# A change to a kernel

A Trainium2 kernel in raw Bass. Each change is traced through the code before it is run; then its result is given, and at the end why.

## The inputs

From the reference program:

~~~python
kernel_name = 'mk_adj_preln_d2_adj_r2_9f16a1'
~~~

The reference program's inputs, by name, type and shape:

~~~text
x: float32 [2048, 512]
adj: float32 [2048, 2048]
L0_gnn_W_seq: float32 [512, 512]
L0_gnn_a1: float32 [32]
L0_gnn_a2: float32 [32]
L0_gnn_W_out: float32 [512, 512]
L0_gnn_b_out: float32 [512]
L1_gnn_W_q: float32 [512, 512]
L1_gnn_b_q: float32 [512]
L1_gnn_W_k: float32 [512, 512]
L1_gnn_b_k: float32 [512]
L1_gnn_W_v: float32 [512, 512]
L1_gnn_b_v: float32 [512]
~~~

## The kernel

This version passes the check below. Parts that the changes do not touch are left out, as marked.

~~~python
from contextlib import ExitStack
import concourse.bass as bass
from concourse import mybir
ALU = mybir.AluOpType
ACT = mybir.ActivationFunctionType
AX_X = mybir.AxisListType.X
F32 = mybir.dt.float32
I32 = mybir.dt.int32
U32 = mybir.dt.uint32
BF16 = mybir.dt.bfloat16
P = 128
N = 2048
D = 512
T = N // P
C = D // P
H = 16
DH = D // H
SX = D + 2 * H
# ... lines 19 to 21 left out
SCALE = float(D) ** -0.5
AR = 4
XR = 6
SG = D + H
TOP = 8
SLOT_TILES = [15, 11, 6, 3, 2, 1, 1, 1]
LONE_RANK = 13 * P + P // 2
# ... lines 29 to 41 stand in the diff
PAD = LONE * P - LN
SIGNS = 12
DX = D + 1
HALF = D // 2 + 1
W2 = 2 * (DH + 1)
SHARED = max(2 * T * 3 * W2 + T * LONE * P, RING * SG + 3 * D)
PAY = TOP + 2 + H
CAPS = [N + 1.0] + [float(P * SLOT_TILES[TOP - 1 - c]) for c in range(1, TOP)]
MASKS = 5 + TOP
NBAD = TOP + 1 + 2 * T + T * TOP
# ... lines 52 to 54 left out
def build(nc, x, adj, w_seq_d, a1_d, a2_d, w_out_d, b_out_d, wq_d, bq_d, wk_d, bk_d, wv_d, bv_d, out):
    ctx = ExitStack()
    with ctx:
        def sb(name, shape, dt=F32, stack=ctx):
            return stack.enter_context(nc.sbuf_tensor(name, shape, dt))
# ... lines 60 to 62 left out
        bank = [psum[:, i, :] for i in range(8)]
# ... lines 64 to 67 left out
        ident = sb("ident", [P, P])
# ... lines 69 to 71 left out
        w_qk = sb("w_qk", [P, C, DX])
        wv_t = sb("wv_t", [P, C, D])
# ... lines 74 to 79 left out
        bias_rows = sb("bias_rows", [P, 3, DX], BF16)
        ones_b = sb("ones_b", [P, P], BF16)
# ... lines 82 to 138 left out
        before = sb("before", [P, P], stack=first)
# ... lines 140 to 158 left out
        with block:
# ... lines 160 to 189 left out
            def _(pool):
# ... lines 191 to 209 left out
                def step(ins):
                    n[0] += 1
                    ins.then_inc(pool_step, 1)
                    pool.wait_ge(pool_step, n[0])
# ... lines 214 to 267 left out
                s1 = seq_all[:, :, D + H:SX]
# ... lines 269 to 368 left out
                def step(ins):
                    n[0] += 1
                    ins.then_inc(dve_step, 1)
                    dve.wait_ge(dve_step, n[0])
# ... lines 373 to 439 left out
            def _(pe):
# ... lines 441 to 493 left out
                pe.matmul(bank[7][:, 0:P], count_b[:, :].to_broadcast([P, P]), before_b[:, :], start=False, stop=True).then_inc(place_mm, 1)
                pe.wait_ge(running, 1)
                pe.wait_ge(hT_done, T)
                pe.transpose(bank[0][0:H, 0:P], max_h[:, :], ident[:, :]).then_inc(max_tr, 1)
# ... lines 498 to 508 left out
def sparse_layers(nc, v):
# ... lines 510 to 516 left out
    with ctx:
        def sb(name, shape, dt=F32, stack=ctx):
            return stack.enter_context(nc.sbuf_tensor("s_" + name, shape, dt))
# ... lines 520 to 523 left out
            def step(ins):
                n[0] += 1
                ins.then_inc(s, 1)
                eng.wait_ge(s, n[0])
            return step
        own = tab[:, :, TOP:TOP + 1]
        s1_rank = tab[:, :, TOP + 2:].bitcast(F32)
        degree = tab[:, :, TOP + 1].bitcast(F32)
        x1 = sb("x1", [P, T, D])
        lone = sb("lone", [P, LONE, D])
        valid = sb("valid", [P, T, TOP])
        pen = sb("pen", [P, T, TOP])
        has = sb("has", [P, T])
        has_not = sb("has_not", [P, T])
# ... lines 538 to 541 left out
        hot_set, s1_mm, s1_copied, prep_step, fac_ready, fac_exp, tot_mm = (
            sem(k) for k in "hot_set s1_mm s1_copied prep_step fac_ready fac_exp tot_mm".split())
        bc_done, sign_done, twos_done, pad_set, r1_done, r2_done, mm_done, evac_done = (
            sem(k) for k in "bc_done sign_done twos_done pad_set r1_done r2_done mm_done evac_done".split())
# ... lines 546 to 555 left out
        ev = x1[:, T // 2:T, :].rearrange("p t n -> p (t n)")[:, 0:H * LONE * W2].rearrange("p (h k w) -> p h k w", h=H, k=LONE)
        rec = sb("rec", [P, H, LONE, 1], stack=lone_ctx)
        at = 0
        late = carve(RING * SG).rearrange("p (s n) -> p s n", n=SG)
        spare = [carve(D) for _ in range(3)]
        assert at <= SHARED
        h_acc = spare[2]
        e = [bout_bc[:, :], u_bias_bc[:, 0:D]]
        early = sb("early", [P, EARLY, SG], stack=lone_ctx)
        sc = sb("sc", [P, NSLOT, H], stack=lone_ctx)
        top = sb("top", [P, T, H], stack=lone_ctx)
        st6, mv2, ve, rs, nm = (sb(k, [P, 2, w], stack=lone_ctx) for k, w in (("st6", 6), ("mv2", 2), ("ve", 1), ("rs", 1), ("nm", 1)))
        flat = w_seq[:, :, :].rearrange("p c n -> p (c n)")
        hid = [flat[:, H * W2:H * W2 + D], flat[:, H * W2 + D:H * W2 + 2 * D], spare[0], spare[1]]
        hidT = hT[:, 0, :]
# ... lines 571 to 590 stand in the diff
        h1_tr, h1T_done, u_done, u_copied, elu_in, summed, lone_done = (
            sem(k) for k in "h1_tr h1T_done u_done u_copied elu_in summed lone_done".split())
        h1_stored = [sem(f"h1_stored{i}") for i in range(2)]
        x_late = [sem(f"x_late{t}") for t in range(T // 2)]
        x1_stored, h_sum_mm = sem("x1_stored"), sem("h_sum_mm")
        z_ready, z_exp, agg_ready, a_tr, aT_done, o_done, o_ready, dot_done, base_ready, sums_ready, weights_ready, none_set = (
            sem(k) for k in "z_ready z_exp agg_ready a_tr aT_done o_done o_ready dot_done base_ready sums_ready weights_ready none_set".split())
        out_stored = [sem(f"out_stored{i}") for i in range(4)]
        z, zq, zp = (hT[:, 1, k * T * TOP:(k + 1) * T * TOP].rearrange("p (t s) -> p t s", t=T) for k in range(3))
        zc, zm, e0, den, z_t = (hT[:, 1, 3 * T * TOP + k * T:3 * T * TOP + (k + 1) * T] for k in range(5))
# ... lines 601 to 603 left out
        hb = [h_t[:, 0, :], h_t[:, 1, :], spare[0], spare[1]]
        o_t = [lone[:, 0, :], lone[:, 1, :], lone[:, 2, :], bv_bc[:, :]]
        aT = [hidT, e[0]]
# ... lines 607 to 609 left out
        PARTS = [(0, 4), (5, 2), (7, 2), (9, 3), (12, 4)]
# ... lines 611 to 625 left out
        with block:
            @block.vector
            def _(dve):
                step = chain(dve, prep_step)
                def split_two(n):
# ... lines 631 to 637 left out
                    dve.tensor_tensor(split[i][:, :, 1, :], split[i][:, :, 0, :], top_half(split[i][:, :, 0, :]),
                                      ALU.subtract).then_inc(r1_done, 1)
# ... lines 640 to 646 left out
                def evacuate(n):
                    i = n % 2
                    dve.wait_ge(mm_done, n + 1)
                    dve.tensor_reduce(ev[:, n, :, :], acc(i)[:, :, 0:3 * W2].rearrange("p b (k w) -> p b w k", k=3),
                                      AX_X, ALU.add).then_inc(evac_done, 1)
# ... lines 652 to 661 left out
                def tables():
                    dve.wait_ge(tab_loaded, 48)
                    step(dve.tensor_tensor(a_fac[:, :, :], s1_rank[:, LONE0:LONE0 + LONE, :],
                                           s2_max[:, :].unsqueeze(1).to_broadcast([P, LONE, H]), ALU.add))
                    step(dve.tensor_scalar(c_fac[:, :, :], a_fac[:, :, :], ALPHA - 1.0, 0.0, ALU.mult, ALU.min))
                    dve.tensor_scalar(a_fac[:, :, :], a_fac[:, :, :], 1.0 - ALPHA, 0.0, ALU.mult, ALU.min).then_inc(fac_ready, 1)
                    step(dve.tensor_tensor(valid[:, :, :], degree.unsqueeze(2).to_broadcast([P, T, TOP]),
                                           slot_no[:, :].unsqueeze(1).to_broadcast([P, T, TOP]), ALU.is_gt))
                    dve.tensor_scalar(pen[:, :, :], valid[:, :, :], 1.0, FAR, ALU.subtract, ALU.mult)
# ... lines 671 to 728 stand in the diff
                    step(dve.bn_aggr(mv2[:, b, :], st6[:, b, :]))
                    if t >= 2:
                        dve.wait_ge(rstd_ready, t - 1)
                    dve.tensor_scalar(ve[:, b, :], mv2[:, b, 1:2], EPS, None, ALU.add).then_inc(var_ready, 1)
                def norm_bias(t):
# ... lines 734 to 737 left out
                    dve.scalar_tensor_tensor(nm[:, b, :], mv2[:, b, 0:1], -1.0, rs[:, b, :], ALU.mult, ALU.mult).then_inc(ln_ready, 1)
                def accumulate(t):
# ... lines 740 to 742 left out
                    else:
                        dve.wait_ge(summed, t)
                        dve.tensor_tensor(h_acc[:, :], h_acc[:, :], h_t[:, t % 2, :], ALU.add).then_inc(summed, 1)
                def lone_rows(k):
# ... lines 747 to 753 left out
                    step(dve.tensor_tensor(up, up, down, ALU.add))
                    if k == 0:
                        step(dve.tensor_scalar(up[:, :, DH:DH + 1], up[:, :, DH:DH + 1], TINY, None, ALU.max))
                    step(dve.reciprocal(rec[:, :, k, :], up[:, :, DH:DH + 1]))
                    dve.tensor_tensor(lone[:, k, :].rearrange("p (h d) -> p h d", d=DH), up[:, :, 0:DH],
                                      rec[:, :, k, :].to_broadcast([P, H, DH]), ALU.mult).then_inc(lone_done, 1)
                    dve.wait_ge(lone_done, k + 1)
                for n in range(1, H):
                    split_two(n)
                    twos(n)
                    evacuate(n - 1)
# ... lines 765 to 780 stand in the diff
                    if 0 <= k - 2 < T:
                        accumulate(k - 2)
                    if k - 1 < T:
# ... lines 784 to 805 stand in the diff
                    t0, n = PARTS[g]
# ... lines 807 to 812 stand in the diff
                    step(dve.tensor_tensor(zz, zz, qq, ALU.add))
                    step(dve.tensor_reduce(m, zz, AX_X, ALU.max))
                    step(dve.tensor_scalar(m, m, NONE, None, ALU.max))
                    dve.tensor_tensor(zz, zz, bc(zm, t0, n), ALU.subtract).then_inc(z_ready, 1)
                def normalise1(g):
                    t0, n = PARTS[g]
                    zz, qq = z[:, t0:t0 + n, :], zq[:, t0:t0 + n, :]
                    d, e_, t_ = (a[:, t0:t0 + n] for a in (den, e0, z_t))
                    dve.wait_ge(z_exp, g + 1)
                    dve.tensor_tensor(t_, e_, others[:, t0:t0 + n], ALU.mult)
# ... lines 823 to 826 left out
                    dve.tensor_tensor(e_, e_, d, ALU.mult).then_inc(weights_ready, 1)
                    step(dve.tensor_tensor(zz, zz, qq, ALU.subtract))
                    step(dve.tensor_tensor(zz, zz, bc(den, t0, n), ALU.mult))
                def aggregate1(t):
                    h = hb[t % 4]
                    dve.wait_ge(base_ready, t + 1)
                    for s in range(SLOTS[t]):
                        last = dve.scalar_tensor_tensor(h, row(FIRST_SLOT[t] + s), z[:, t, s:s + 1], h, ALU.mult, ALU.add)
                        if s < SLOTS[t] - 1:
                            step(last)
                        else:
                            last.then_inc(agg_ready, 1)
                dve.memset(none[:, :], NONE).then_inc(none_set, 1)
# ... lines 840 to 848 stand in the diff
                    aggregate1(t)
                for g in range(1, len(PARTS)):
                    t0, n = PARTS[g]
                    if g > 1:
                        for t in range(PARTS[g - 1][0], t0 - 1):
                            aggregate1(t)
                    scores1(g)
                    if g > 1:
                        aggregate1(t0 - 1)
# ... lines 858 to 861 left out
            def _(act):
                act.wait_ge(s1_mm, 1)
                act.activation(s1t, bank[0][0:3 * H, 0:LN], ACT.Copy).then_inc(s1_copied, 1)
# ... lines 865 to 872 left out
                    last.then_inc(sign_done, 1)
                act.wait_ge(fac_ready, 1)
# ... lines 875 to 895 stand in the diff
                for k in range(T + 1):
                    if k < T:
                        act.wait_ge(hid_tr, k + 1)
# ... lines 899 to 921 stand in the diff
                            act.wait_ge(x1_ready, k - 1)
# ... lines 923 to 933 stand in the diff
                    if SLOTS[t]:
                        act.activation(hb[t % 4], h_sum, ACT.Copy, scale=e0[:, t:t + 1]).then_inc(base_ready, 1)
                    else:
                        act.activation(hb[t % 4], h_sum, ACT.Copy, scale=1.0 / N).then_inc(base_ready, 1)
                def exp_scores1(g):
                    t0, n = PARTS[g]
                    act.wait_ge(z_ready, g + 1)
                    act.activation(z[:, t0:t0 + n, :], z[:, t0:t0 + n, :], ACT.Exp)
                    act.activation(e0[:, t0:t0 + n], zm[:, t0:t0 + n], ACT.Exp, bias=none[:, :], scale=-1.0).then_inc(z_exp, 1)
                    act.wait_ge(weights_ready, g + 1)
                def output(t):
# ... lines 945 to 951 stand in the diff
                    act.wait_ge(h1_stored[i], T // 2 * 16)
                exp_scores1(0)
                base_of(0)
                base_of(1)
                for k in range(T):
# ... lines 957 to 959 left out
                    act.activation(aT[k % 2], bank[k % 2], ACT.Copy).then_inc(aT_done, 1)
                    if k + 2 < T:
                        if k + 2 in first_of:
                            exp_scores1(first_of[k + 2])
# ... lines 964 to 969 stand in the diff
                sp.wait_ge(rec_stored, T * 16)
                ranked = record_dram.rearrange("(t p) c -> p t c", p=P)
                sp.dma_start(tab[:, 0:FULL, :], ranked[:, ORDER[0]:T, :]).then_inc(tab_loaded, 16)
                sp.dma_start(tab[:, FULL:T:2, :], ranked[:, 0:6, :]).then_inc(tab_loaded, 16)
                sp.dma_start(tab[:, FULL + 1:T:2, :], ranked[:, 6:11, :]).then_inc(tab_loaded, 16)
            @block.gpsimd
            def _(pool):
                def scatter(lo, hi):
                    for t in range(lo, hi):
                        pool.indirect_dma_start(record_dram[:, :], bass.IndirectOffsetOnAxis(rank[:, t:t + 1], 0),
                                                tab[:, t, :], None).then_inc(rec_stored, 16)
                def early_x(t):
                    pool.indirect_dma_start(x1[:, t, :], None, x[:, :],
                                            bass.IndirectOffsetOnAxis(own[:, t, :], 0)).then_inc(x_got, 16)
                def early_row(slot):
                    t = max(k for k in range(FULL + 1) if FIRST_SLOT[k] <= slot and SLOTS[k])
                    pool.indirect_dma_start(early[:, slot, :], None, seq_dram[:, :],
                                            bass.IndirectOffsetOnAxis(tab[:, t, slot - FIRST_SLOT[t]:slot - FIRST_SLOT[t] + 1], 0)).then_inc(got[t], 16)
                scatter(0, 5)
                for n in range(H):
                    i = n % 2
                    pool.wait_ge(r1_done, n + 1)
                    pool.tensor_tensor(split[i][:, :, 2, :], split[i][:, :, 1, :], top_half(split[i][:, :, 1, :]),
                                       ALU.subtract).then_inc(r2_done, 1)
# ... lines 994 to 997 left out
                    if n >= 6:
                        for k in range(2 * (n - 6), 2 * (n - 5)):
                            if k < EARLY:
# ... lines 1001 to 1015 stand in the diff
                        pool.wait_ge(h1_done, t - 1)
# ... lines 1017 to 1028 stand in the diff
                def gather1(t):
                    for s in range(SLOTS[t]):
                        pool.indirect_dma_start(row(FIRST_SLOT[t] + s), None, h1_dram[:, :],
                                                bass.IndirectOffsetOnAxis(tab[:, t, s:s + 1], 0)).then_inc(got[t], 16)
                def put(t):
# ... lines 1034 to 1040 stand in the diff
                    pool.wait_ge(h1_stored[i], T // 2 * 16)
                for t in range(9):
                    gather1(t)
# ... lines 1044 to 1050 left out
            def _(pe):
# ... lines 1052 to 1064 left out
                for n in range(H):
# ... lines 1066 to 1071 left out
                    if n >= 2:
                        pe.wait_ge(evac_done, n - 1)
                    for j in range(T):
                        rhs = top_half(split[i][:, j:j + 1, :, :].rearrange("p t k w -> p t (k w)"))
                        for k in range(LONE):
                            last = pe.matmul(acc(i)[:, k, 0:3 * W2], ind[i][:, j, k * P:(k + 1) * P],
# ... lines 1078 to 1088 stand in the diff
                    if k >= 2:
                        pe.wait_ge(x1_ready, k - 1)
                    pe.matmul(bank[2 + k % 2], ones_b[:, :], bias_rows[:, 0, 0:D], start=True, stop=False)
                    for c in range(C):
                        last = pe.matmul(bank[2 + k % 2], hidT[:, c * P:(c + 1) * P], w_out[:, c, :],
                                         start=False, stop=(c == C - 1))
                    last.then_inc(proj_done, 1)
# ... lines 1096 to 1141 stand in the diff
                    else:
                        pe.wait_ge(base_ready, k + 1)
# ... lines 1144 to 1164 stand in the diff
                transposes1(0)
                for k in range(1, T):
                    if k in first_of:
                        products(k - 1)
                        transposes1(k)
# ... lines 1170 to 1175 stand in the diff
    ctx = ExitStack()
    (x, adj, out, bank, ident, ones, seq_all, w_out, w_qk, wv_t, bout_bc, bv_bc, u_bias_bc, s2t_dram,
     h_t, hT) = (v[k] for k in (
        "x adj out bank ident ones seq_all w_out w_qk wv_t bout_bc bv_bc u_bias_bc s2t_dram h_t hT").split())
    with ctx:
# ... lines 1181 to 1185 left out
        h1T = sb("d_h1T", [P, C, N])
# ... lines 1187 to 1192 left out
        hid, xt, y, e = sb("d_hid", [P, D]), sb("d_x", [P, D]), sb("d_y", [P, D]), sb("d_e", [P, D])
# ... lines 1194 to 1206 left out
        hidT_tr, hidT_done, proj_done, y_ready, elu_exp, ln_ready, h1_done, h1_tr, h1T_done, x1_stored, x1_ready = (
            sem(s) for s in "hidT_tr hidT_done proj_done y_ready elu_exp ln_ready h1_done h1_tr h1T_done x1_stored x1_ready".split())
# ... lines 1209 to 1212 left out
        u_done, u_copied, z_done, z_ready, p_done, p_tr, pT_done, agg_done, agg_ready, aT_tr, aT_done, o_done, o_ready = (
            sem(s) for s in "u_done u_copied z_done z_ready p_done p_tr pT_done agg_done agg_ready aT_tr aT_done o_done o_ready".split())
# ... lines 1215 to 1241 left out
        with block:
# ... lines 1243 to 1248 left out
            def _(sp):
                with sp.Fori(0, T) as t:
                    sp.dma_start(adj_t[:, :], adj[bass.ds(t * P, P), :]).then_inc(adj_loaded, 16)
                    sp.dma_start(xt[:, :], x[bass.ds(t * P, P), :]).then_inc(x_loaded, 16)
                    with sp.Fori(0, H) as h:
                        k = t * H + h
                        sp.wait_ge(pv_done, k + 1)
                        sp.dma_start(s2_bc[:, :], s2t_dram[bass.ds(h, 1), :].rearrange("a n -> (a n)").partition_broadcast(P)).then_inc(s2_loaded, 16)
                    sp.wait_ge(h1_done, t + 1)
                    sp.dma_start(x1_dram[bass.ds(t * P, P), :], y[:, :]).then_inc(x1_stored, 16)
# ... lines 1259 to 1261 left out
            def dve_tail(dve, t):
# ... lines 1263 to 1265 left out
                dve.tensor_tensor(y[:, :], bank[4][:, :], bout_bc[:, :], ALU.add).then_inc(tail_step, 1)
                dve.wait_ge(tail_step, at + 1)
                dve.tensor_scalar(e[:, :], y[:, :], 0.0, None, ALU.min).then_inc(y_ready, 1)
                dve.scalar_tensor_tensor(y[:, :], y[:, :], 0.0, xt[:, :], ALU.max, ALU.add).then_inc(tail_step, 1)
                dve.wait_ge(tail_step, at + 2)
                dve.wait_ge(elu_exp, t + 1)
                dve.scalar_tensor_tensor(y[:, :], e[:, :], -1.0, y[:, :], ALU.add, ALU.add).then_inc(tail_step, 1)
# ... lines 1273 to 1278 left out
                dve.tensor_scalar(small[:, 5:6], mv2[:, 1:2], EPS, None, ALU.add).then_inc(var_ready, 1)
                dve.wait_ge(rstd_ready, t + 1)
                dve.scalar_tensor_tensor(small[:, 4:5], mv2[:, 0:1], -1.0, small[:, 3:4], ALU.mult, ALU.mult).then_inc(ln_ready, 1)
# ... lines 1282 to 1285 left out
            def _(dve):
                with dve.Fori(0, T) as t:
                    dve.wait_ge(adj_loaded, t * 16 + 16)
                    dve.tensor_scalar(adj_t[:, :], adj_t[:, :], 1.0, MASK, ALU.subtract, ALU.mult).then_inc(pen_ready, 1)
                    dve.wait_ge(pen_ready, t + 1)
                    dve.memset(v["gate"][:, :], 0.0)
                    with dve.Fori(0, H) as h:
# ... lines 1293 to 1295 left out
                        dve.tensor_scalar(s2_bc[:, :], s2_bc[:, :], seq_all[:, :, :].rearrange("p t n -> p (t n)")[:, bass.ds(t * SX + h + (D + H), 1)],
                                          None, ALU.add).then_inc(dve_step, 1)
                        dve.wait_ge(dve_step, at + 1)
                        dve.scalar_tensor_tensor(z[:, :], s2_bc[:, :], ALPHA, s2_bc[:, :], ALU.mult, ALU.max).then_inc(dve_step, 1)
# ... lines 1300 to 1472 left out
~~~

## The check

Each version is built for the chip and then run in the instruction-level simulator with its race detector on. The run must end, and the outputs must be finite and agree with the reference within bounds. A version can fail by a data race, a semaphore race, a deadlock, NaN or inf, wrong values, a read of memory that it has not written, or a refusal by the build. The simulator fills memory that was never written with NaN and refuses most reads of bytes that still belong to an earlier tile.

## Change 1, to the kernel above

~~~diff
--- before.py
+++ after.py
@@ -29,13 +29,22 @@
 ORDER = [11, 12, 13, 14, 15, 0, 6, 1, 7, 2, 8, 3, 9, 4, 10, 5]
 SLOTS = [sum(n > t for n in SLOT_TILES) for t in ORDER]
 FIRST_SLOT = [sum(SLOTS[:k]) for k in range(T + 1)]
-NSLOT = FIRST_SLOT[T]
+NSLOT = FIRST_SLOT[T] - 4
 EARLY = 12
 RING = 20
 FULL = 4 + 1
-GROUPS = [(0, 4)] + [(t, 1) for t in range(FULL, T)]
-GATHER = {0: (8, 9), 1: (10,), 2: (11,), 3: (12,), 6: (13,), 7: (14,), 8: (15,)}
-U_AT = {**{k: (k - 3,) for k in range(3, 12)}, 13: (9,), 15: (10,)}
+GROUPS = [(5,), (6, 8, 10, 12, 14), (7,), (9,), (11,), (13,), (15,)]
+SCORES_AT = {3: 1, 4: 2, 6: 3, 8: 4, 10: 5, 12: 6}
+PLACE = {t: p for p, t in enumerate(t for g in GROUPS for t in g)}
+SCORE = {t: sum(SLOTS[i] for i in PLACE if PLACE[i] < PLACE[t]) for t in PLACE}
+LATE = {6: 0, 8: 2, 10: 4, 12: 6, 14: 8, 7: 10, 9: 15, 11: 10, 13: 15, 15: 0}
+FREED_BY = {11: 7, 13: 9, 15: 8}
+GATHER = {0: ((10, 0, 2),), 1: ((12, 0, 2),), 2: ((14, 0, 2),), 3: ((9, 0, 2),), 4: ((9, 2, 4),), 6: ((11, 0, 3),), 8: ((13, 0, 3),), 10: ((15, 0, 3),)}
+NO_SLOT = 4
+U_SEQ = [t for t in range(T) if t != NO_SLOT]
+U_NO = {t: i for i, t in enumerate(U_SEQ)}
+U1_AT = {4: 14, 6: 15}
+U_AT = {3: 0, 4: 1, 5: 2, 6: 3, 8: 5, 10: 6, 12: 7, 14: 8}
 LONE0 = ORDER.index(LONE_RANK // P)
 LONE = T - LONE_RANK // P
 LN = N - LONE_RANK
@@ -571,20 +580,17 @@
         def h1T(t):
             return early[:, t % EARLY, 0:D]
         def h1T_free(t):
-            return sum(f <= t % EARLY for f in FIRST_SLOT[:FULL + 1])
+            return max(sum(f <= t % EARLY for f in FIRST_SLOT[:FULL + 1]) - 2, 0)
         u_all = seq_all
         def G(t):
             lo, n = FIRST_SLOT[t], SLOTS[t]
             if lo < EARLY:
                 return early[:, lo:lo + n, :]
-            lo = (lo - EARLY) % RING
-            assert lo + n <= RING
-            return late[:, lo:lo + n, :]
-        def freed_by(t):
-            if FIRST_SLOT[t] < EARLY + RING:
-                return 0
-            last = FIRST_SLOT[t + 1] - 1 - RING
-            return sum(f <= last for f in FIRST_SLOT[:T])
+            return late[:, LATE[t]:LATE[t] + n, :]
+        def h1_no(t):
+            return t + (t < NO_SLOT)
+        def u_bank(t):
+            return 6 if t >= EARLY or U_NO[t] % 2 else 4
         got = [sem(f"got_{t}") for t in range(T)]
         sc_ready, sc_exp, hid_ready, hid_tr, hidT_done, proj_done, elu_exp, x1_ready, var_ready, rstd_ready, ln_ready, h1_done = (
             sem(k) for k in "sc_ready sc_exp hid_ready hid_tr hidT_done proj_done elu_exp x1_ready var_ready rstd_ready ln_ready h1_done".split())
@@ -671,58 +677,59 @@
                     step(dve.tensor_scalar(has[:, :], degree, 1.0, None, ALU.min))
                     dve.tensor_scalar(has_not[:, :], has[:, :], -1.0, 1.0, ALU.mult, ALU.add)
                     dve.tensor_scalar(others[:, :], degree, -1.0, float(N), ALU.mult, ALU.add)
+                def group(g):
+                    tiles = GROUPS[g]
+                    K, n, o, p = SLOTS[tiles[0]], len(tiles), SCORE[tiles[0]], PLACE[tiles[0]]
+                    seg = sc[:, o:o + n * K, :].rearrange("p (n k) h -> p n k h", k=K)
+                    best = top[:, p:p + n, :]
+                    return tiles, K, n, seg, best, best.unsqueeze(2).to_broadcast([P, n, K, H])
                 def scores(g):
-                    t0, n = GROUPS[g]
-                    K, o = SLOTS[t0], FIRST_SLOT[t0]
-                    seg = sc[:, o:o + n * K, :].rearrange("p (n k) h -> p n k h", k=K)
-                    for t in range(t0, t0 + n):
+                    tiles, K, n, seg, best, best_k = group(g)
+                    for i, t in enumerate(tiles):
                         dve.wait_ge(got[t], 16 * K)
-                    lo = G(t0) if n == 1 else early[:, o:o + n * K, :]
-                    s1 = s1_rank[:, t0:t0 + n, :].unsqueeze(2).to_broadcast([P, n, K, H])
-                    step(dve.tensor_tensor(seg, lo[:, :, D:SG].rearrange("p (n k) h -> p n k h", k=K), s1, ALU.add))
+                        last = dve.tensor_tensor(seg[:, i, :, :], G(t)[:, :, D:SG], s1_rank[:, t:t + 1, :].to_broadcast([P, K, H]), ALU.add)
+                        step(last)
                     step(dve.scalar_tensor_tensor(seg, seg, ALPHA, seg, ALU.mult, ALU.max))
-                    step(dve.tensor_tensor(seg, seg, pen[:, t0:t0 + n, 0:K].unsqueeze(3).to_broadcast([P, n, K, H]), ALU.add))
-                    step(dve.tensor_reduce(top[:, t0:t0 + n, :], seg.rearrange("p n k h -> p n h k"), AX_X, ALU.max))
-                    dve.tensor_tensor(seg, seg, top[:, t0:t0 + n, :].unsqueeze(2).to_broadcast([P, n, K, H]),
-                                      ALU.subtract).then_inc(sc_ready, 1)
+                    far = pen[:, tiles[0]:tiles[-1] + 1:2, 0:K] if n > 1 else pen[:, tiles[0]:tiles[0] + 1, 0:K]
+                    step(dve.tensor_tensor(seg, seg, far.unsqueeze(3).to_broadcast([P, n, K, H]), ALU.add))
+                    step(dve.tensor_reduce(best, seg.rearrange("p n k h -> p n h k"), AX_X, ALU.max))
+                    dve.tensor_tensor(seg, seg, best_k, ALU.subtract).then_inc(sc_ready, 1)
                 def normalise(g):
-                    t0, n = GROUPS[g]
-                    K, o = SLOTS[t0], FIRST_SLOT[t0]
-                    seg = sc[:, o:o + n * K, :].rearrange("p (n k) h -> p n k h", k=K)
+                    tiles, K, n, seg, best, best_k = group(g)
                     dve.wait_ge(sc_exp, g + 1)
-                    step(dve.tensor_reduce(top[:, t0:t0 + n, :], seg.rearrange("p n k h -> p n h k"), AX_X, ALU.add))
-                    step(dve.reciprocal(top[:, t0:t0 + n, :], top[:, t0:t0 + n, :]))
-                    step(dve.tensor_tensor(seg, seg, top[:, t0:t0 + n, :].unsqueeze(2).to_broadcast([P, n, K, H]), ALU.mult))
+                    step(dve.tensor_reduce(best, seg.rearrange("p n k h -> p n h k"), AX_X, ALU.add))
+                    step(dve.reciprocal(best, best))
+                    step(dve.tensor_tensor(seg, seg, best_k, ALU.mult))
                 def aggregate(t):
-                    hb, K, o = hid[t % 4], SLOTS[t], FIRST_SLOT[t]
+                    hb, K = hid[t % 4], SLOTS[t]
                     if t >= 4:
                         dve.wait_ge(hid_tr, t - 3)
                     if not K:
                         dve.tensor_copy(hb, lone[:, t - LONE0, :]).then_inc(hid_ready, 1)
                         return
+                    if K == 1:
+                        dve.wait_ge(got[t], 16)
+                        step(dve.tensor_scalar(hb, G(t)[:, 0, 0:D], has[:, t:t + 1], None, ALU.mult))
+                        dve.scalar_tensor_tensor(hb, lone[:, t - LONE0, :], has_not[:, t:t + 1], hb, ALU.mult, ALU.add).then_inc(hid_ready, 1)
+                        return
+                    o = SCORE[t]
                     rows = G(t)[:, :, 0:D].rearrange("p k (h d) -> p k h d", h=H)
                     w = sc[:, o:o + K, :].unsqueeze(3).to_broadcast([P, K, H, DH])
-                    if K == 1:
-                        last = dve.tensor_tensor(hb.rearrange("p (h d) -> p h d", h=H), rows[:, 0, :, :], w[:, 0, :, :], ALU.mult)
-                    else:
-                        step(dve.tensor_tensor(rows, rows, w, ALU.mult))
-                        last = dve.tensor_tensor(hb, G(t)[:, 0, 0:D], G(t)[:, 1, 0:D], ALU.add)
-                        for s in range(2, K):
-                            step(last)
-                            last = dve.tensor_tensor(hb, hb, G(t)[:, s, 0:D], ALU.add)
-                    if LONE0 <= t < LONE0 + LONE:
+                    step(dve.tensor_tensor(rows, rows, w, ALU.mult))
+                    last = dve.tensor_tensor(hb, G(t)[:, 0, 0:D], G(t)[:, 1, 0:D], ALU.add)
+                    for s in range(2, K):
                         step(last)
-                        step(dve.tensor_scalar(hb, hb, has[:, t:t + 1], None, ALU.mult))
-                        last = dve.scalar_tensor_tensor(hb, lone[:, t - LONE0, :], has_not[:, t:t + 1], hb, ALU.mult, ALU.add)
+                        last = dve.tensor_tensor(hb, hb, G(t)[:, s, 0:D], ALU.add)
                     last.then_inc(hid_ready, 1)
                 def residual(t):
                     b = t % 2
-                    dve.wait_ge(elu_exp, t + 1)
+                    dve.wait_ge(elu_in, t + 1)
                     if t == 0:
                         dve.wait_ge(x_got, T // 2 * 16)
                     if t >= T // 2:
                         dve.wait_ge(x_late[t - T // 2], 16)
                     step(dve.scalar_tensor_tensor(x1[:, t, :], bank[2 + b], 0.0, x1[:, t, :], ALU.max, ALU.add))
+                    dve.wait_ge(elu_exp, t + 1)
                     dve.scalar_tensor_tensor(x1[:, t, :], e[b], -1.0, x1[:, t, :], ALU.add, ALU.add).then_inc(x1_ready, 1)
                     dve.wait_ge(x1_ready, t + 1)
                     step(dve.bn_stats(st6[:, b, :], x1[:, t, :]))
@@ -765,16 +772,11 @@
                     if n == TABLES:
                         tables()
                 scores(0)
-                normalise(0)
-                aggregate(0)
                 evacuate(H - 1)
-                aggregate(1)
-                scores(1)
                 dve.wait_ge(tot_mm, 1)
                 dve.wait_ge(fac_exp, 1)
                 lone_rows(0)
                 aggregate(2)
-                starts = {t0: g for g, (t0, n) in enumerate(GROUPS)}
                 for k in range(1, T + 2):
                     if k - 1 < T:
                         residual(k - 1)
@@ -784,22 +786,28 @@
                         norm_bias(k - 1)
                     if k < LONE:
                         lone_rows(k)
-                    if k + 2 in starts:
-                        normalise(starts[k + 2])
-                    if k + 4 in starts and k + 4 > FULL:
-                        scores(starts[k + 4])
+                    if k == 3:
+                        normalise(0)
+                    if k - 1 in SCORES_AT:
+                        normalise(SCORES_AT[k - 1])
+                    if k in SCORES_AT:
+                        scores(SCORES_AT[k])
                     if k + 2 < T:
                         aggregate(k + 2)
                 dots = [0]
                 def dot(t):
                     dve.wait_ge(got[t], 32 * SLOTS[t])
-                    dve.wait_ge(u_copied, t + 1)
+                    dve.wait_ge(u_copied, U_NO[t] + 1)
                     for s in range(SLOTS[t]):
                         dots[0] += 1
                         if dots[0] > 2:
                             dve.wait_ge(dot_done, dots[0] - 2)
                         dve.tensor_tensor_reduce(junk[:, dots[0] % 2, :], u_all[:, t, 0:D], row(FIRST_SLOT[t] + s), SCALE, 0.0,
                                                  ALU.mult, ALU.add, z[:, t, s:s + 1]).then_inc(dot_done, 1)
+                def constants(lo, hi):
+                    dve.wait_ge(u_copied, U_NO[hi - 1] + 1)
+                    step(dve.tensor_scalar(zc[:, lo:hi], u_all[:, lo:hi, D], SCALE, None, ALU.mult))
+                    step(dve.tensor_tensor(zp[:, lo:hi, :], pen[:, lo:hi, :], zc[:, lo:hi].unsqueeze(2).to_broadcast([P, hi - lo, TOP]), ALU.add))
                 def bc(a, t0, n):
                     return a[:, t0:t0 + n].unsqueeze(2).to_broadcast([P, n, TOP])
                 def scores1(g):
@@ -807,6 +815,8 @@
                     zz, qq, m = z[:, t0:t0 + n, :], zq[:, t0:t0 + n, :], zm[:, t0:t0 + n]
                     for t in range(t0, t0 + n):
                         dot(t)
+                    if t0 == EARLY:
+                        constants(EARLY, T)
                     dve.wait_ge(dot_done, dots[0])
                     step(dve.tensor_tensor(zz, zz, zp[:, t0:t0 + n, :], ALU.add))
                     step(dve.tensor_scalar(qq, zz, 0.0, NONE, ALU.is_equal, ALU.mult))
@@ -840,9 +850,7 @@
                 step(dve.memset(z[:, :, :], 0.0))
                 dve.wait_ge(h_sum_mm, 1)
                 dve.tensor_copy(h_sum, bank[0]).then_inc(sums_ready, 1)
-                dve.wait_ge(u_copied, T)
-                step(dve.tensor_scalar(zc[:, :], u_all[:, :, D], SCALE, None, ALU.mult))
-                step(dve.tensor_tensor(zp[:, :, :], pen[:, :, :], zc[:, :].unsqueeze(2).to_broadcast([P, T, TOP]), ALU.add))
+                constants(0, EARLY)
                 scores1(0)
                 normalise1(0)
                 for t in range(4):
@@ -875,21 +883,20 @@
                 act.activation(a_fac[:, :, :], a_fac[:, :, :], ACT.Exp)
                 act.activation(c_fac[:, :, :], c_fac[:, :, :], ACT.Exp).then_inc(fac_exp, 1)
                 def exp_scores(g):
-                    t0, n = GROUPS[g]
-                    o = FIRST_SLOT[t0]
-                    seg = sc[:, o:o + n * SLOTS[t0], :]
+                    tiles = GROUPS[g]
+                    o = SCORE[tiles[0]]
+                    seg = sc[:, o:o + len(tiles) * SLOTS[tiles[0]], :]
                     act.wait_ge(sc_ready, g + 1)
                     act.activation(seg, seg, ACT.Exp).then_inc(sc_exp, 1)
                 exp_scores(0)
-                exp_scores(1)
-                starts = {t0: g for g, (t0, n) in enumerate(GROUPS)}
                 def copy_u(t):
-                    act.wait_ge(u_done, t + 1)
-                    act.activation(u_all[:, t, 0:HALF], bank[4 + 2 * (t % 2)][:, 0:HALF], ACT.Copy)
-                    act.activation(u_all[:, t, HALF:DX], bank[5 + 2 * (t % 2)][:, 0:DX - HALF], ACT.Copy).then_inc(u_copied, 1)
+                    act.wait_ge(u_done, U_NO[t] + 1)
+                    act.activation(u_all[:, t, 0:HALF], bank[u_bank(t)][:, 0:HALF], ACT.Copy)
+                    act.activation(u_all[:, t, HALF:DX], bank[u_bank(t) + 1][:, 0:DX - HALF], ACT.Copy).then_inc(u_copied, 1)
                 def copy_h1T(t):
-                    act.wait_ge(h1_tr, t + 1)
-                    act.wait_ge(hid_ready, h1T_free(t))
+                    act.wait_ge(h1_tr, h1_no(t))
+                    if h1T_free(t):
+                        act.wait_ge(hid_ready, h1T_free(t))
                     if t >= EARLY:
                         act.wait_ge(u_done, t - EARLY + 1)
                     act.activation(h1T(t), bank[1], ACT.Copy).then_inc(h1T_done, 1)
@@ -899,23 +906,19 @@
                         if k:
                             act.wait_ge(proj_done, k)
                         act.activation(hidT, bank[0], ACT.Copy).then_inc(hidT_done, 1)
-                    for t in U_AT.get(k, ()):
-                        copy_u(t)
-                    if k == T:
-                        copy_u(T - 5)
-                    if k >= 2:
+                    if k in U_AT:
+                        copy_u(U_AT[k])
+                    if k >= 2 and k - 2 != NO_SLOT:
                         copy_h1T(k - 2)
                     if k >= 1:
                         t = k - 1
                         act.wait_ge(ln_ready, t + 1)
                         if t >= 2:
-                            act.wait_ge(h1_tr, t - 1)
+                            act.wait_ge(h1_tr, h1_no(t - 2))
                             act.wait_ge(summed, t - 1)
                             act.wait_ge(h1_stored[t % 2], 16 * (t // 2))
                         act.activation(h_t[:, t % 2, :], x1[:, t, :], ACT.Relu, bias=nm[:, t % 2, :],
                                        scale=rs[:, t % 2, :]).then_inc(h1_done, 1)
-                    if k + 4 in starts and k + 4 > FULL:
-                        exp_scores(starts[k + 4])
                     if k < T:
                         act.wait_ge(proj_done, k + 1)
                         if k >= 2:
@@ -923,11 +926,14 @@
                         act.activation(e[k % 2], bank[2 + k % 2], ACT.Relu, scale=-1.0).then_inc(elu_in, 1)
                         act.wait_ge(elu_in, k + 1)
                         act.activation(e[k % 2], e[k % 2], ACT.Exp, scale=-1.0).then_inc(elu_exp, 1)
-                copy_u(T - 4)
-                copy_u(T - 3)
+                    if k in SCORES_AT:
+                        exp_scores(SCORES_AT[k])
+                copy_u(9)
+                copy_u(10)
+                copy_u(11)
                 copy_h1T(T - 1)
-                copy_u(T - 2)
-                copy_u(T - 1)
+                copy_u(12)
+                copy_u(13)
                 def base_of(t):
                     if t >= 4:
                         act.wait_ge(a_tr, t - 3)
@@ -945,7 +951,7 @@
                     act.wait_ge(o_done, t + 1)
                     if t >= 4:
                         act.wait_ge(out_stored[t % 4], 16 * (t // 4))
-                    act.activation(o_t[t % 4], bank[2 + t % 6], ACT.Relu).then_inc(o_ready, 1)
+                    act.activation(o_t[t % 4], bank[2 + t % 4], ACT.Relu).then_inc(o_ready, 1)
                 act.wait_ge(sums_ready, 1)
                 act.wait_ge(none_set, 1)
                 for i in range(2):
@@ -964,6 +970,8 @@
                         base_of(k + 2)
                     if k >= 1:
                         output(k - 1)
+                    if k in U1_AT:
+                        copy_u(U1_AT[k])
                 output(T - 1)
             @block.sync
             def _(sp):
@@ -1001,15 +1009,15 @@
                                 early_row(k)
                             else:
                                 early_x(k - EARLY)
-                def gather(t):
-                    if freed_by(t):
-                        pool.wait_ge(hid_ready, freed_by(t))
-                    for s in range(SLOTS[t]):
+                def gather(t, lo, hi):
+                    if t in FREED_BY:
+                        pool.wait_ge(hid_ready, FREED_BY[t] - 1)
+                    for s in range(lo, hi):
                         pool.indirect_dma_start(G(t)[:, s, :], None, seq_dram[:, :],
                                                 bass.IndirectOffsetOnAxis(tab[:, t, s:s + 1], 0)).then_inc(got[t], 16)
                 pool.wait_ge(mm_done, H)
-                gather(FULL + 1)
-                gather(FULL + 2)
+                for t in (6, 8, 7):
+                    gather(t, 0, SLOTS[t])
                 for t in range(T):
                     pool.wait_ge(var_ready, t + 1)
                     if t >= 2:
@@ -1017,12 +1025,12 @@
                         pool.wait_ge(ln_ready, t - 1)
                     pool.tensor_tensor(rs[:, t % 2, :], ve[:, t % 2, :], power[:, :], ALU.pow).then_inc(rstd_ready, 1)
                     pool.indirect_dma_start(out[:, :], bass.IndirectOffsetOnAxis(own[:, t, :], 0), x1[:, t, :], None).then_inc(x1_stored, 16)
-                    for k in GATHER.get(t, ()):
-                        gather(k)
-                    if 1 <= t <= T // 2:
+                    for part in GATHER.get(t, ()):
+                        gather(*part)
+                    if 2 <= t < 2 + T // 2:
                         pool.wait_ge(lone_done, LONE)
-                        pool.indirect_dma_start(x1[:, T // 2 + t - 1, :], None, x[:, :],
-                                                bass.IndirectOffsetOnAxis(own[:, T // 2 + t - 1, :], 0)).then_inc(x_late[t - 1], 16)
+                        pool.indirect_dma_start(x1[:, T // 2 + t - 2, :], None, x[:, :],
+                                                bass.IndirectOffsetOnAxis(own[:, T // 2 + t - 2, :], 0)).then_inc(x_late[t - 2], 16)
                     pool.wait_ge(h1_done, t + 1)
                     pool.indirect_dma_start(h1_dram[:, :], bass.IndirectOffsetOnAxis(own[:, t, :], 0),
                                             h_t[:, t % 2, :], None).then_inc(h1_stored[t % 2], 16)
@@ -1034,7 +1042,7 @@
                     pool.wait_ge(o_ready, t + 1)
                     pool.indirect_dma_start(out[:, :], bass.IndirectOffsetOnAxis(own[:, t, :], 0),
                                             o_t[t % 4], None, compute_op=ALU.add).then_inc(out_stored[t % 4], 16)
-                pool.wait_ge(hid_ready, T)
+                pool.wait_ge(hid_ready, T - 2)
                 pool.wait_ge(x1_stored, T * 16)
                 pool.wait_ge(proj_done, T)
                 for i in range(2):
@@ -1078,11 +1086,15 @@
                                              rhs.rearrange("p t w -> p (t w)"), start=(j == 0 and k != 1), stop=(j == T - 1 and k != 0))
                     last.then_inc(mm_done, 1)
                 def transposes(k):
-                    pe.wait_ge(hid_ready, k + 1)
+                    if k < 2:
+                        pe.wait_ge(got[k], 16)
+                    else:
+                        pe.wait_ge(hid_ready, k - 1)
                     if k:
                         pe.wait_ge(hidT_done, k)
+                    rows = early[:, k, 0:D] if k < 2 else hid[k % 4]
                     for c in range(C):
-                        last = pe.transpose(bank[0][:, c * P:(c + 1) * P], hid[k % 4][:, c * P:(c + 1) * P], ident[:, :])
+                        last = pe.transpose(bank[0][:, c * P:(c + 1) * P], rows[:, c * P:(c + 1) * P], ident[:, :])
                     last.then_inc(hid_tr, 1)
                 def project(k):
                     pe.wait_ge(hidT_done, k + 1)
@@ -1096,46 +1108,48 @@
                 def transposes_h1(t):
                     pe.wait_ge(h1_done, t + 1)
                     if t:
-                        pe.wait_ge(h1T_done, t)
+                        pe.wait_ge(h1T_done, h1_no(t) - 1)
                     for c in range(C):
                         last = pe.transpose(bank[1][:, c * P:(c + 1) * P], h_t[:, t % 2, c * P:(c + 1) * P], ident[:, :])
                     last.then_inc(h1_tr, 1)
                 def queries(t):
-                    pe.wait_ge(h1T_done, t + 1)
-                    if t >= 2:
-                        pe.wait_ge(u_copied, t - 1)
-                    else:
-                        pe.wait_ge(lone_done, LONE)
+                    pe.wait_ge(h1T_done, h1_no(t))
+                    pe.wait_ge(lone_done, LONE)
+                    used = [U_NO[i] for i in U_SEQ if i < t and u_bank(i) == u_bank(t)]
+                    if used:
+                        pe.wait_ge(u_copied, used[-1] + 1)
                     for i, (lo, hi) in enumerate(((0, HALF), (HALF, DX))):
-                        pe.matmul(bank[4 + 2 * (t % 2) + i][:, 0:hi - lo], ones_b[:, :], bias_rows[:, 1, lo:hi], start=True, stop=False)
+                        pe.matmul(bank[u_bank(t) + i][:, 0:hi - lo], ones_b[:, :], bias_rows[:, 1, lo:hi], start=True, stop=False)
                     for c in range(C):
                         for i, (lo, hi) in enumerate(((0, HALF), (HALF, DX))):
-                            last = pe.matmul(bank[4 + 2 * (t % 2) + i][:, 0:hi - lo], h1T(t)[:, c * P:(c + 1) * P], w_qk[:, c, lo:hi],
+                            last = pe.matmul(bank[u_bank(t) + i][:, 0:hi - lo], h1T(t)[:, c * P:(c + 1) * P], w_qk[:, c, lo:hi],
                                              start=False, stop=(c == C - 1))
                     last.then_inc(u_done, 1)
-                pe.wait_ge(evac_done, H)
-                for k in range(2):
-                    for b in range(2):
-                        last = pe.matmul(bank[4 + 2 * k + b][:, 0:H // 2 * (DH + 1)], ident[:, k:k + 1].to_broadcast([P, P]),
-                                         ev[:, b * H // 2:(b + 1) * H // 2, 0, k * (DH + 1):(k + 1) * (DH + 1)])
-                last.then_inc(tot_mm, 1)
+                pe.wait_ge(evac_done, H - 1)
                 for k in range(T):
                     transposes(k)
-                    for t in U_AT.get(k, ()):
-                        queries(t)
-                    if k >= 2:
+                    if k == 0:
+                        pe.wait_ge(evac_done, H)
+                        for k in range(2):
+                            for b in range(2):
+                                last = pe.matmul(bank[4 + 2 * k + b][:, 0:H // 2 * (DH + 1)], ident[:, k:k + 1].to_broadcast([P, P]),
+                                                 ev[:, b * H // 2:(b + 1) * H // 2, 0, k * (DH + 1):(k + 1) * (DH + 1)])
+                        last.then_inc(tot_mm, 1)
+                    if k in U_AT:
+                        queries(U_AT[k])
+                    if k >= 2 and k - 2 != NO_SLOT:
                         transposes_h1(k - 2)
                     project(k)
-                queries(T - 5)
                 transposes_h1(T - 2)
-                queries(T - 4)
-                queries(T - 3)
+                queries(9)
+                queries(10)
+                queries(11)
                 transposes_h1(T - 1)
+                queries(12)
                 pe.wait_ge(summed, T)
                 pe.wait_ge(hidT_done, T)
                 pe.matmul(bank[0], ones[:, 0:P], h_acc).then_inc(h_sum_mm, 1)
-                queries(T - 2)
-                queries(T - 1)
+                queries(13)
                 def transposes1(k):
                     if SLOTS[k]:
                         pe.wait_ge(agg_ready, with_slots[k + 1])
@@ -1144,21 +1158,21 @@
                     if k >= 2:
                         pe.wait_ge(aT_done, k - 1)
                     if k == 1:
-                        pe.wait_ge(h1T_done, T)
+                        pe.wait_ge(h1T_done, T - 1)
                     for c in range(C):
                         last = pe.transpose(bank[k % 2][:, c * P:(c + 1) * P], hb[k % 4][:, c * P:(c + 1) * P], ident[:, :])
                     last.then_inc(a_tr, 1)
                 def products(t):
                     pe.wait_ge(aT_done, t + 1)
-                    if t >= 6:
-                        pe.wait_ge(o_ready, t - 5)
+                    if t >= 4:
+                        pe.wait_ge(o_ready, t - 3)
                     elif t < 2:
                         pe.wait_ge(x1_ready, T)
                     else:
-                        pe.wait_ge(u_copied, T)
-                    pe.matmul(bank[2 + t % 6], ones_b[:, :], bias_rows[:, 2, 0:D], start=True, stop=False)
+                        pe.wait_ge(u_copied, U_NO[11] + 1)
+                    pe.matmul(bank[2 + t % 4], ones_b[:, :], bias_rows[:, 2, 0:D], start=True, stop=False)
                     for c in range(C):
-                        last = pe.matmul(bank[2 + t % 6], aT[t % 2][:, c * P:(c + 1) * P], wv_t[:, c, :],
+                        last = pe.matmul(bank[2 + t % 4], aT[t % 2][:, c * P:(c + 1) * P], wv_t[:, c, :],
                                          start=False, stop=(c == C - 1))
                     last.then_inc(o_done, 1)
                 pe.wait_ge(sums_ready, 1)
@@ -1170,6 +1184,8 @@
                     else:
                         transposes1(k)
                         products(k - 1)
+                    if k in U1_AT:
+                        queries(U1_AT[k])
                 products(T - 1)
         lone_ctx.close()
 def dense_layers(nc, v):
~~~

### Trace

1. Hunks, in order.
   - Constants: NSLOT 40→36; new GROUPS, SCORES_AT, SCORE, LATE, FREED_BY, GATHER, U_NO, U_AT, U1_AT.
   - `G`, `u_bank`: indices into `early`, `late` and banks 4 to 7; `h1T_free`, `h1_no`: counts for waits.
   - DVE scores/normalise/aggregate: `sc`, `top`, `hid`; `hid_ready` now starts at tile 2.
   - `residual` waits `elu_in` first and `elu_exp` later.
   - DVE main loop: new order of scores and normalise. `constants` replaces the whole-tensor `zc`/`zp`.
   - ACT: `exp_scores`, `copy_u`, `copy_h1T`, order of copies, `output` on banks 2 to 5.
   - Pool: partial gathers, `x_late` one trip later, `hid_ready` T-2.
   - PE: `transposes` reads `early` for tiles 0 and 1; the `tot_mm` block moves into the tile loop; `queries`, `products` and the tail order change.

2. Tables by hand. SLOTS = [1,1,1,1,0,8,2,5,2,4,2,3,2,3,2,3], sum 40; FIRST_SLOT = 0,1,2,3,4,4,12,14,19,21,25,27,30,32,35,37,40. The groups leave out the four one-slot tiles, so the scores need 36 places: SCORE is 5:0, 6:8, 8:10, 10:12, 12:14, 14:16, 7:18, 9:23, 11:27, 13:30, 15:33, ending at 36. That fits `sc`. `pen[:, 6:15:2, 0:2]` names five tiles, matching n = 5.

3. Do the `late` places overlap? 6:0-1, 8:2-3, 10:4-5, 12:6-7, 14:8-9, 7:10-14, 9:15-18 are disjoint and below 20. Tile 11 reuses tile 7's after `hid_ready` 6; aggregates start at tile 2, so tile 7 is the sixth. Tile 13 waits 8 (tile 9) and tile 15 waits 7 (tile 8, with 6 before it). Each reuse is closed by `pool.wait_ge(hid_ready, FREED_BY[t] - 1)`.

4. Are the DVE's early-exit values right? For K = 1 the old softmax over one slot gives weight 1, so copying the row times `has` agrees. Tiles 2 and 3 keep the `lone` mix. Tiles 0 and 1 had no mix before and are read raw by PE after `pe.wait_ge(got[k], 16)`, which is the full count of one DMA.

5. Group timing on DVE. k=3: normalise(0), scores(1), aggregate(5). k=4: normalise(1), scores(2), aggregate(6). k=8: scores(4), aggregate(10); k=9: normalise(4), aggregate(11). k=12: scores(6); k=13: normalise(6), aggregate(15). scores(1) needs got[14], issued by Pool at t=2 after `var_ready` 3, which residual(2) raises earlier in the same trip. No cycle there.

6. `h1T` places. Slots 0 and 1 give a free count of 0. Their previous reader is PE's transposes(0) and (1), ahead of transposes_h1(0); the Trainium skill's TensorE page says matmuls complete in program order, so `h1_tr` covers that read. Slot 2 waits `hid_ready` 1 (tile 2); slots 5 to 11 wait 4 (tile 5). h1T(15) sits in slot 3 and waits `u_done` 4, after queries(3). `h1_no` gives 4 for tile 3 and 5 for tile 5, agreeing with the skipped tile 4.

7. U order: ACT copies 0,1,2,3,5,6,...,15, matching `U_NO`. Banks: tile 11 has U_NO 10, so bank 4; tiles 12 to 15 use bank 6. products(2) and (3) on banks 4 and 5 wait `u_copied` 11, the copy of tile 11. Later products stay in banks 2 to 5, clear of queries(14) and (15) in 6 and 7. `constants(0, EARLY)` reads column D of the unqueried tile 4, but no PARTS entry covers tile 4, so that value goes nowhere.
   Whether `junk` or `h_sum` lies in `early` stands in left-out lines, and so does `acc`'s bank map against the new `evac_done` H-1 wait.

8. Now the moved block in PE:
   `for k in range(T): transposes(k)`, `if k == 0:`, `pe.wait_ge(evac_done, H)`, `for k in range(2): for b in range(2): ...`, then `project(k)`.
   Does the inner loop disturb the outer name? Both are plain Python loops in one function, and the inner one binds the same `k`. On the first trip `transposes(0)` is emitted, the inner loop ends with k = 1, and the rest of the trip runs with k = 1. `1 in U_AT` is false, `k >= 2` is false, and `project(1)` is emitted in place of `project(0)`. The outer iterator then supplies 1: `transposes(1)` and `project(1)` again. `project(0)` never appears.

9. Follow `project(1)` on the machine. It begins `pe.wait_ge(hidT_done, k + 1)`, hence `hidT_done` >= 2. On PE's queue this stands before `transposes(1)`. The increments of `hidT_done` come from ACT: `act.activation(hidT, bank[0], ACT.Copy).then_inc(hidT_done, 1)`, one per tile. At k=0 ACT waits `hid_tr` 1, which transposes(0) gives, and raises `hidT_done` to 1. The same trip then waits `proj_done` 1, which only `project` raises. ACT's second copy would also need `act.wait_ge(hid_tr, 2)`, which needs `transposes(1)`.
   PE waits for the second copy; ACT waits for `proj_done` 1 from PE. Neither can move.

10. Could another increment free it? `proj_done` is raised only by `last.then_inc(proj_done, 1)` in `project`, and `hidT_done` only by that ACT copy among the printed lines of `sparse_layers`. DVE then stops in residual(0) on `elu_in` 1, which ACT issues after `proj_done`; Pool stops on `var_ready` 1. The tot matmuls themselves are right: they use inner k 0 and 1 and raise `tot_mm`, so DVE gets past `lone_rows(0)`. The stall is met afterwards and does not depend on timing.

11. Weighing. The printed slot, bank and count changes hold up; the shadowed `k` is a certain circular wait on every schedule of the sparse path. A bank conflict between transposes(0) in bank 0 and the last `acc` evacuation would come earlier, but it rests on an unseen map. The forecast is a hang in the first sparse layer, with PE at `hidT_done` >= 2 and ACT at `proj_done` >= 1.

Verdict before the run: it deadlocks (chance of passing: 3 in 100).

### Result

The version deadlocked.

~~~text
DeadlockException: Deadlock detected!
simulate(): machine quiescent with 26 timeline(s) still parked — deadlock:
  Core 0: PE waits for ACT, ACT waits for PE.
  The program has branches, so an instruction said to be still to come may never run.
  Core 0: PE is stuck at I-4467 (Matmult, kernel.py:1103): s_hidT_done (Sem199) is 1 and must be >= 2. ACT I-2502 (Activation, kernel.py:908) would add 1, but comes 3 instructions after I-2497, where ACT is stuck; 14 more instructions would add to it.
  Core 0: ACT is stuck at I-2497 (Act
~~~

## Trying a fix

Steps 8 and 9 found it: PE stuck on `s_hidT_done` at 1 needing 2 is the stray first `project(1)`; the ACT line is cut. The inner `for k in range(2)` needs its own name; no other printed loop rebinds an outer index still in use.

~~~diff
--- before.py
+++ after.py
@@ -1131,8 +1131,8 @@
                     if k == 0:
                         pe.wait_ge(evac_done, H)
-                        for k in range(2):
+                        for i in range(2):
                             for b in range(2):
-                                last = pe.matmul(bank[4 + 2 * k + b][:, 0:H // 2 * (DH + 1)], ident[:, k:k + 1].to_broadcast([P, P]),
-                                                 ev[:, b * H // 2:(b + 1) * H // 2, 0, k * (DH + 1):(k + 1) * (DH + 1)])
+                                last = pe.matmul(bank[4 + 2 * i + b][:, 0:H // 2 * (DH + 1)], ident[:, i:i + 1].to_broadcast([P, P]),
+                                                 ev[:, b * H // 2:(b + 1) * H // 2, 0, i * (DH + 1):(i + 1) * (DH + 1)])
                         last.then_inc(tot_mm, 1)
                     if k in U_AT:
~~~

With `i` inside, the first trip emits `project(0)`, which needs `hidT_done` 1 and raises `proj_done` 1, so both engines move; the four total matmuls are unchanged. The rename adds no wait and no space. The remaining risk is a hidden fault: `dot` no longer follows a wait for all `u_copied`, so `junk` may meet an `h1T` place that later `queries` still read. The printed counts agree, which makes a pass likelier than not. Chance of passing: 66 in 100.

The patched version passed the check.

The pass confirms that the rename cures the fault: `project(0)` is emitted, and no wait or space is added. It adds no order and gives up nothing of the change. The risk that `junk` meets an `h1T` place rested on left-out lines, and the check reported nothing there. No run tested any other hunk alone, and the patched version was not run on a chip.

## Why change 1 failed

The deciding rule comes from the code: Python keeps one `k` per function, and a wait can never be met when its increment stands behind that wait in the cycle. Before the change the total matmuls had their own `for k in range(2):` ahead of `for k in range(T):`, so the value left over was harmless. A chip would hang too (not run): the Trainium skill's page on debugging hangs lists unsatisfiable semaphore waits as a cause.

The trace in hindsight. The verdict before the run was right, and for the real cause. Step 8 decided it by emitting the first trip with the shadowed `k`; steps 9 and 10 closed the cycle.

Steps 7 and 11 left `junk`, `h_sum` and `acc`'s bank map open, since those lines are left out. The patched version keeps `pe.wait_ge(evac_done, H - 1)` and the other hunks, and the check met no fault there; this settles nothing about the chip. The bank conflict that step 11 raised as possible was not reported.

To carry over. When a block with its own loop is moved into another Python loop of the same function, compare the loop variable names and emit the rest of that trip by hand with the value the inner loop leaves behind.
